# A change to a kernel

A Trainium2 kernel in raw Bass. Each change is traced through the code before it is run; then its result is given, and at the end why.

## The inputs

From the reference program:

~~~python
kernel_name = 'mk_prb_d1_jaxref_r2_3a6c15'
~~~

The reference program's inputs, by name, type and shape:

~~~text
L0_attn_x: float32 [4, 2048, 512]
L0_attn_Wqkv: float32 [512, 1536]
L0_attn_conv_w: float32 [512, 32, 4]
L0_attn_conv_b: float32 [512]
L0_attn_null_k: float32 [1, 1, 512]
L0_attn_null_v: float32 [1, 1, 512]
L0_attn_W_out: float32 [512, 512]
L0_attn_b_out: float32 [512]
L0_ffn_router_w: float32 [64, 512]
L0_ffn_e_bias: float32 [64]
L0_ffn_gate_w: float32 [64, 512, 256]
L0_ffn_up_w: float32 [64, 512, 256]
L0_ffn_down_w: float32 [64, 256, 512]
L0_ffn_sh_gate_w: float32 [512, 1024]
L0_ffn_sh_up_w: float32 [512, 1024]
L0_ffn_sh_down_w: float32 [1024, 512]
~~~

## The kernel

This version passes the check below. Parts that the changes do not touch are left out, as marked.

~~~python
from contextlib import ExitStack
import numpy as np
import concourse.bass as bass
from concourse import mybir
F32 = mybir.dt.float32
F32R = mybir.dt.float32r
BF16 = mybir.dt.bfloat16
I32 = mybir.dt.int32
ALU = mybir.AluOpType
ACT = mybir.ActivationFunctionType
AX = mybir.AxisListType.X
P = 128
BATCH, SEQ, DIM = 4, 2048, 512
TOK = BATCH * SEQ
HEADS, DH, CF = 16, 32, 4
NC = SEQ // CF
DC = DIM // P
HPC = P // DH
EXPERTS, TOPK, GROUPS, TOPG = 64, 8, 8, 4
# ... lines 20 to 24 left out
TB = 512
TPB = TB // P
NSTEP = TOK // TB
NTILE = TOK // P
CPB = TB // CF
RB = 256
RT = RB // P
# ... lines 32 to 35 left out
def hold(eng, sem, value, passed):
    eng.wait_ge(sem, value)
    eng.sem_inc(passed, 1)
class Steps:
    def __init__(self, eng, sem, base, passed=None):
        self.eng, self.sem, self.base, self.passed, self.n = eng, sem, base, passed, 0
# ... lines 42 to 47 left out
    def hold(self):
        hold(self.eng, self.sem, self.base + self.n, self.passed)
def opener(nc, ctx, tag=""):
    def sb(name, shape, dt=F32):
        return ctx.enter_context(nc.sbuf_tensor(tag + name, shape, dt))
# ... lines 53 to 67 left out
SLOTS = 12
HALF = HSH // 2
HJ = HALF // P
KM = 3 * DH + 2 * HPC
KN = KM + 2 * HPC
NG = NTILE // 4
GU_UNITS = 3
GOPS = 13
class Early:
    def __init__(self, nc, ctx):
        sb, _, sem = opener(nc, ctx, "ab_")
        self.q = sb("q", [KN, HPC, QC], F32R)
        self.kc = sb("kc", [KM, HPC, NC], F32R)
        self.vc = sb("vc", [P, NC // P, P])
# ... lines 82 to 84 left out
        self.head_rows = sb("head_rows", [KM, HPC])
        self.mask = sb("mask", [P, NC])
        self.ident = sb("ident", [P, P])
        self.raw = sb("raw", [P, 2 * DC * P])
        self.heads_in = sem("heads_in")
        self.loaded = sem("loaded")
    def load(self, sp, t, scratch):
        sp.dma_start(self.head_rows[3 * DH:KM, :], t["head_rows"]).then_inc(self.heads_in, 16)
        sp.dma_start(scratch[0:KN, 0, 0:P], t["null_heads"]).then_inc(self.heads_in, 16)
        sp.dma_start(self.mask[:, :], t["key_mask"]).then_inc(self.loaded, 16)
        sp.dma_start(self.nullv[:, :], t["null_v_col"]).then_inc(self.loaded, 16)
        for i, part in enumerate(("hi", "hi", "lo")):
            sp.dma_start(self.q[i * DH:(i + 1) * DH, :, :].bitcast(F32),
# ... lines 98 to 104 stand in the diff
                         src[:, 0:P].rearrange("(k p) n -> p k n", p=P)).then_inc(self.loaded, 16)
    def place_heads(self, dve, kc):
        return dve.tensor_copy(kc[3 * DH:KM, :, :], self.head_rows[3 * DH:KM, :, None].broadcast_to([2 * HPC, HPC, NC]))
    def prepare(self, dve, scratch):
# ... lines 109 to 118 stand in the diff
        sb, ps, sem = opener(nc, ctx)
        wraw = [sb(f"a_wraw{i}", [P, DC, DIM]) for i in range(2)]
# ... lines 121 to 129 stand in the diff
        trif = sb("a_trif", [P, P])
        tri = sb("a_tri", [P, P], BF16)
        ones = sb("a_ones", [P, P], BF16)
        before = sb("a_before", [P, GROUPS, GROUPS])
        mhalf = sb("a_mhalf", [P, TPB])
        x = sb("a_x", [P, TPB, DIM])
        xn = sb("a_xn", [P, TPB, DIM])
        xT = sb("a_xT", [P, DC, TB])
        xT_hi = sb("a_xT_hi", [P, DC, TB], F32R)
        xT_lo = sb("a_xT_lo", [P, DC, TB], F32R)
        qs = sb("a_qs", [P, DC, TB])
# ... lines 141 to 148 stand in the diff
        ve = sb("a_ve", [P, TPB])
        y0 = sb("a_y0", [P, TPB])
        ya = sb("a_ya", [P, TPB])
        yb = sb("a_yb", [P, TPB])
        rstd = sb("a_rstd", [P, TPB])
# ... lines 154 to 183 left out
        bank = [ps(f"a_bank{i}", [P, 512]) for i in range(8)]
# ... lines 185 to 188 left out
        late_w_in = sem("a_late_w_in")
# ... lines 190 to 192 left out
        passed = t["passed"]
# ... lines 194 to 210 left out
        kc_out = sem("a_kc_out")
        vc_out = sem("a_vc_out")
# ... lines 213 to 215 left out
        spare_zeroed = sem("a_spare_zeroed")
        spare_out = sem("a_spare_out")
        blank_ready = sem("a_blank_ready")
        cnt_out = sem("a_cnt_out")
        filled = {k: sem(f"a_filled_{k}") for k in A_PER}
# ... lines 221 to 227 stand in the diff
            def load_x(s):
                sp.dma_start(x[:, :, :], t["x"][bass.ds(s * TB, TB), :].rearrange("(i p) c -> p i c", p=P))\
                    .then_inc(x_in, 16)
            def load_wq(i):
# ... lines 232 to 239 stand in the diff
            sp.dma_start(wrt[:, :, 0:EXPERTS], t["router_t"].rearrange("(k p) n -> p k n", p=P)).then_inc(w_in, 16)
# ... lines 241 to 247 stand in the diff
                hold(sp, xn_ready, (s + 1) * TPB, passed)
                if not last:
                    load_x(s + 1)
                sp.dma_start(t["xn"][bass.ds(s * TB, TB), :].rearrange("(i p) c -> p i c", p=P), xn[:, :, :])\
                    .then_inc(xn_out, 16)
            def step(s, ahead, last):
                if not ahead:
                    sp.wait_ge(q_out, 32 * s)
                    sp.wait_ge(kc_out, 32 * s)
                    sp.wait_ge(vc_out, 16 * s)
                    sp.wait_ge(wq_lo_ready, 3)
                    early.load(sp, t, wraw[0])
                hold(sp, xT_lo_ready, (s + 1) * DC, passed)
                for dst, src in ((t["xT_hi"], xT_hi), (t["xT_lo"], xT_lo)):
                    sp.dma_start(dst[:, :, bass.ds(s * TB, TB)].rearrange("c p n -> p c n"), src[:, :, :].bitcast(F32))\
                        .then_inc(xT_out, 16)
                if ahead:
                    next_x(s + 1, last)
                hold(sp, q_split, s * 2 + 2, passed)
                for dst, src in ((t["q_lo"], qs[:, :, :]), (t["q_hi"], q_hi[:, :, :].bitcast(F32))):
# ... lines 268 to 274 stand in the diff
                hold(sp, emptied["pos"], nth("pos", s, 0), passed)
                sp.dma_start(t["pos"][:, bass.ds(s * TPB * EXPERTS, TPB * EXPERTS)],
                             posm[:, :, :].rearrange("p a e -> p (a e)")).then_inc(pos_out, 16)
                hold(sp, w8_ready, s + 1, passed)
                sp.dma_start(t["w8"][:, bass.ds(s * TPB * TOPK, TPB * TOPK)], w8[:, :, :].rearrange("p a k -> p (a k)"))\
                    .then_inc(w8_out, 16)
            sp.wait_ge(spare_zeroed, 1)
            for dst in (t["xn"], t["base0"]):
                sp.dma_start(dst[TOK:TOK + P, :], spare[:, :]).then_inc(spare_out, 16)
            def clear(s):
                sp.dma_start(t["base1"][bass.ds(s * TB, TB), :].rearrange("(i p) c -> p i c", p=P),
                             spare[:, None, :].broadcast_to([P, TPB, DIM])).then_inc(spare_out, 16)
            sp.dma_start(t["base1"][TOK:TOK + P, :], spare[:, :]).then_inc(spare_out, 16)
# ... lines 288 to 300 left out
            sp.wait_ge(early.loaded, 16 * 11)
        @block.gpsimd
        def _(pool):
            pool.memset(blank[:, :, 1], 0).then_inc(blank_ready, 1)
            pool.iota(blank[:, :, 0], pattern=[[0, NCOL]], base=TOK, channel_multiplier=1).then_inc(blank_ready, 1)
            pool.wait_ge(w_in, 16 * NLOADS)
            def inv_sqrt(s):
                pool.wait_ge(var_ready, s + 1)
                pool.tensor_tensor(y0[:, :], ve[:, :], mhalf[:, :], ALU.pow).then_inc(pow_ready, 1)
            def split(ready, count, x, hi, done, s):
                hold(pool, ready, count, passed)
                pool.tensor_copy(hi[:, :, :], x[:, :, :]).then_inc(done, 1)
                pool.wait_ge(done, s * 2 + 1)
                pool.tensor_tensor(x[:, :, :], x[:, :, :], hi[:, :, :].bitcast(F32), ALU.subtract).then_inc(done, 1)
# ... lines 315 to 323 left out
        def _(act):
            def turned(s):
                for k in range(DC):
                    act.wait_ge(filled["xT"], nth("xT", s, k))
                    act.copy(xT[:, k, :], bank[k][:, :]).then_inc(emptied["xT"], 1)
            def split_x(s, first):
                if not first:
                    act.wait_ge(filled["qkv"], nth("qkv", s - 1, 11))
                    act.wait_ge(xT_out, 32 * s)
                act.wait_ge(emptied["xT"], nth("xT", s, DC - 1))
                for k in range(DC):
                    act.copy(xT_hi[:, k, :], xT[:, k, :]).then_inc(xT_hi_ready, 1)
            def step(s, first, last):
                act.wait_ge(filled["router"], nth("router", s, 0))
# ... lines 338 to 341 left out
                tiles = slice(s * TPB, (s + 1) * TPB) if isinstance(s, int) else bass.ds(s * TPB, TPB)
                act.copy(early.s_null[:, tiles, :], routed[:, :, EXPERTS:ROUTED]).then_inc(emptied["router"], 1)
                for i in range(12):
                    if i == 8 and not last:
                        turned(s + 1)
                    act.wait_ge(filled["qkv"], nth("qkv", s, i))
                    src = bank[RING_BANK[("qkv", i)]]
                    if i == 0 and not first:
                        act.wait_ge(q_out, 32 * s)
                    if i < 4:
                        act.copy(qs[:, i, :], src[:, :]).then_inc(emptied["qkv"], 1)
                    else:
                        dst = ks if i < 8 else vs
                        act.copy(dst[:, i % 4, :, :], src[:, :].rearrange("p (j c) -> p c j", c=CF))\
                            .then_inc(emptied["qkv"], 1)
                if not last:
                    split_x(s + 1, False)
# ... lines 359 to 368 stand in the diff
            act.wait_ge(w_in, 16 * NLOADS)
            turned(0)
            split_x(0, True)
            act.wait_ge(wq_in[2], 16)
            act.copy(wq_hi[:, :, 2 * DIM:3 * DIM], wraw[0][:, :, :]).then_inc(wq_hi_ready, 1)
# ... lines 374 to 378 left out
        def _(dve):
# ... lines 380 to 383 left out
            def layernorm(s, st, first):
# ... lines 385 to 401 left out
                if not first:
                    dve.wait_ge(filled["xT"], 4 * s)
# ... lines 404 to 407 left out
            def split_x(s):
                for k in range(DC):
                    dve.wait_ge(xT_hi_ready, nth("xT", s, k))
# ... lines 411 to 476 left out
            def pick(s, st, first):
# ... lines 478 to 489 left out
                for k in range(0, TOPK, 2):
# ... lines 491 to 499 left out
                    st.hold()
                dve.sem_inc(w8_ready, 1)
            def step(s, first, last):
                st = Steps(dve, dve_done, s * STEP_MARKS + LN_MARKS + 3, passed)
                if not last:
                    layernorm(s + 1, st, False)
                route(s, st, first)
# ... lines 507 to 517 stand in the diff
                    ptmp[:, :, :], pb[:, 0:TPB * EXPERTS].rearrange("p (a e) -> p a e", a=TPB), 1.0,
                    carry[:, None, :].broadcast_to([P, TPB, EXPERTS]), ALU.add, ALU.add))
                st.wait()
                st.mark(dve.tensor_tensor(posm[:, :, :], ptmp[:, :, :], sel[:, :, :], ALU.mult))
                st.mark(dve.tensor_tensor(carry[:, :], carry[:, :], pb[:, TPB * EXPERTS:(TPB + 1) * EXPERTS], ALU.add))
                st.wait()
                dve.sem_inc(emptied["pos"], 1)
                if last:
# ... lines 526 to 530 left out
            dve.wait_ge(w_in, 16 * NLOADS)
            s0 = Steps(dve, dve_done, 0, passed)
# ... lines 533 to 544 left out
            dve.tensor_reduce(wrt[:, :, EXPERTS:ROUTED], null_terms.rearrange("p k (h d) -> p k h d", d=DH), AX, ALU.add)\
# ... lines 546 to 555 left out
        @block.tensor
        def _(pe):
            def bank_free(kind, i, s, first):
                g = RING.index((kind, i))
                if g >= 4:
# ... lines 561 to 567 stand in the diff
                for k in range(DC):
                    if not first:
# ... lines 570 to 575 stand in the diff
            def step(s, first, last):
                b = bank_free("router", 0, s, first)
                pe.wait_ge(emptied["xT"], nth("xT", s, DC - 1))
                if first:
                    pe.wait_ge(null_w_ready, 1)
                for i in range(TPB):
                    for k in range(DC):
                        last_i = pe.matmul(b[:, i * ROUTED:(i + 1) * ROUTED], xT[:, k, i * P:(i + 1) * P], wrt[:, k, :],
                                           start=k == 0, stop=k == DC - 1)
                last_i.then_inc(filled["router"], 1)
                for m in range(12):
                    b = bank_free("qkv", m, s, first)
# ... lines 588 to 591 left out
                    cols = slice(m * P, (m + 1) * P)
                    for k in range(DC):
                        for n, (wt, xt) in enumerate(((wq_hi, xT_hi), (wq_hi, xT_lo), (wq_lo, xT_hi))):
                            last_i = pe.matmul(b[:, :], wt[:, k, cols], xt[:, k, :], start=k == 0 and n == 0,
                                               stop=k == DC - 1 and n == 2)
# ... lines 597 to 618 stand in the diff
                    dst = b[:, i * EXPERTS:(i + 1) * EXPERTS]
                    for n in range(min(i + 1, TPB)):
# ... lines 621 to 626 stand in the diff
            step(0, True, False)
            with pe.Fori(1, NSTEP - 1) as s:
                step(s, False, False)
            step(NSTEP - 1, False, True)
def stage_b(nc, t, early):
    ctx = ExitStack()
    with ctx:
        sb, ps, sem = opener(nc, ctx, "b_")
        q = [early.q] + [sb(f"q{r}", [KN, HPC, QC], F32R) for r in range(1, 3)]
        kc = [early.kc, sb("kc1", [KM, HPC, NC], F32R)]
        vc = [early.vc, sb("vc1", [P, NC // P, P])]
        null_heads, nullv, mask, ident = early.null_heads, early.nullv, early.mask, early.ident
        ones = sb("ones", [P, DH])
        mx = sb("mx", [P, QTC, HPC])
        nm = sb("nm", [P, QTC, KN], F32R)
        d_null = sb("d_null", [P, QTC, HPC])
# ... lines 643 to 661 left out
        pos = [sb(f"pos{r}", [P, 4, EXPERTS]) for r in range(2)]
# ... lines 663 to 688 left out
        kv_in = [sem(f"kv_in{r}") for r in range(2)]
# ... lines 690 to 772 left out
        def _(sp):
            def load_q(u):
# ... lines 775 to 779 left out
                for i, part in enumerate(("q_hi", "q_hi", "q_lo")):
                    sp.dma_start(q[r][i * DH:(i + 1) * DH, :, :].bitcast(F32),
                                 t[part][c, :, lo_:lo_ + QC].rearrange("(h r) n -> r h n", r=DH)).then_inc(q_in[r], 16)
            def load_kv(g):
                r, b, c = g % 2, g // DC, g % DC
                if g >= 2:
                    sp.wait_ge(t_filled, t_null((g - 1) * NCH - 1) + 1)
# ... lines 787 to 794 stand in the diff
            def load_raw(i):
                r = raw[i % 2]
                hf, j = i // 6, i % 6
                if i >= 2:
                    sp.wait_ge(w_lo_ready, i - 1)
                if j < HJ:
                    cols = slice(hf * HALF + j * P, hf * HALF + (j + 1) * P)
                    for a, src in enumerate((t["sh_gate"], t["sh_up"])):
                        sp.dma_start(r[:, a * DC * P:(a + 1) * DC * P].rearrange("p (k n) -> p k n", k=DC),
                                     src[:, cols].rearrange("(k p) n -> p k n", p=P)).then_inc(raw_in[i % 2], 16)
# ... lines 805 to 808 left out
            def load_xT(s):
# ... lines 810 to 812 left out
                for dst, src in ((xT_hi, t["xT_hi"]), (xT_lo, t["xT_lo"])):
                    sp.dma_start(dst[:, :, :].bitcast(F32), src[:, :, cols].rearrange("c p n -> p c n")).then_inc(xT_in, 16)
            def load_x(s):
                rows = slice(s % NSTEP * TB, (s % NSTEP + 1) * TB)
# ... lines 817 to 820 left out
            def store_x(s):
                rows = slice(s % NSTEP * TB, (s % NSTEP + 1) * TB)
                sp.wait_ge(y_emptied, TPB * (s + 1))
                sp.dma_start(t["base0"][rows, :].rearrange("(i p) c -> p i c", p=P), x[:, :, :]).then_inc(base_out, 16)
# ... lines 825 to 830 left out
            def load_group(g):
# ... lines 832 to 835 left out
                sp.dma_start(pos[r][:, :, :].rearrange("p a e -> p (a e)"), t["pos"][:, cols]).then_inc(group_in[r], 16)
            sp.sem_inc(q_in[0], 48)
            sp.sem_inc(kv_in[0], 64)
# ... lines 839 to 885 left out
        def _(pool):
# ... lines 887 to 893 left out
            def mask_diagonal(u):
                for h in range(HPC):
                    pool.wait_ge(t_emptied, t_index(u, u % NCH, h) + 1)
                    pool.affine_select(p_diag[:, h, :], p_diag[:, h, :], [[1, QC]], ALU.is_ge, 0.0, base=1 - CF,
                                       channel_multiplier=-CF).then_inc(masked, 1)
# ... lines 899 to 904 left out
            for u in range(NU):
# ... lines 906 to 908 left out
                g, part = (u - 1) // GU_UNITS - 1, (u - 1) % GU_UNITS
# ... lines 910 to 916 left out
        def _(act):
            def split_w(i):
# ... lines 919 to 924 left out
                act.copy(chunk((wgu_hi, wd_hi), i), raw[i % 2][:, :]).then_inc(w_hi_ready, 1)
# ... lines 926 to 929 left out
            def exponent(u, kt, h):
                i, n = t_index(u, kt, h), u % NCH
                act.wait_ge(t_filled, i + 1)
                if kt == n:
                    dst = p_diag
# ... lines 935 to 940 left out
                else:
                    c = past_index(u, kt)
                    dst = p_past[c % 2]
# ... lines 944 to 946 left out
                act.activation(dst[:, h, :], ps_t[i % 2][:, :], ACT.Exp, scale=SCALE).then_inc(t_emptied, 1)
# ... lines 948 to 960 left out
            def split_h(s, j):
# ... lines 962 to 964 left out
                act.copy(hT_hi[:, j, :], hT[:, :]).then_inc(h_hi_ready, 1)
# ... lines 966 to 998 left out
        def _(dve):
# ... lines 1000 to 1048 left out
            def invert(u, i):
                dve.wait_ge(den_ready, u + 1)
                part = den[:, i * P:(i + 1) * P]
# ... lines 1052 to 1072 left out
            def group(g, e):
                r = g % 2
                done = g * GOPS + e
# ... lines 1076 to 1142 left out
            for u in range(NU):
                s, gate = steps(u)
                for k in range(SLOTS):
# ... lines 1146 to 1189 left out
                    g, part = (u - 1) // GU_UNITS, (u - 1) % GU_UNITS
                    at = part * SLOTS + k
# ... lines 1192 to 1198 left out
        def _(pe):
# ... lines 1200 to 1210 left out
            def turn_max(u):
                pe.wait_ge(nm_ready, u + 1)
                pe.wait_ge(s_emptied, 16 * u + 15)
                for qt in range(QTC):
                    last = pe.transpose(s_bank(u, 16)[0:KN, qt * P:(qt + 1) * P], nm[:, qt, :].bitcast(F32), ident[:, :])
# ... lines 1216 to 1230 left out
            def values(u, kt):
                g, n = u // NCH, u % NCH
                if kt == n:
                    pe.wait_ge(masked, HPC * (u + 1))
                    src = p_diag
                    if u:
                        pe.wait_ge(od_emptied, u)
                else:
                    pe.wait_ge(t_emptied, t_index(u, kt, HPC - 1) + 1)
                    src = p_past[past_index(u, kt) % 2]
                first, stop = kt == n, kt == n - 1 or n == 0
                for h in range(HPC):
                    head = slice(h * DH, (h + 1) * DH)
                    last = pe.matmul(ps_o[head, :], vc[g % 2][:, kt, head], src[:, h, :], start=first, stop=stop)
                last.then_inc(pv_done, 1)
            def denominators(u):
# ... lines 1247 to 1253 left out
                src = p_sum if n else p_diag
                for h in range(HPC):
                    last = pe.matmul(ps_d[h * DH:(h + 1) * DH, :], ones[:, :], src[:, h, :], start=True, stop=True)
                last.then_inc(d_filled, 1)
            def gate_up(s, j, a, part):
                dst = ps_f[a]
# ... lines 1260 to 1273 left out
                for k in (2 * part, 2 * part + 1):
                    for n, (wt, xt) in enumerate(((wgu_hi, xT_hi), (wgu_hi, xT_lo), (wgu_lo, xT_hi))):
                        last = pe.matmul(dst[:, :], wt[:, j, a, k, :], xt[:, k, :], start=k == 0 and n == 0,
# ... lines 1277 to 1331 left out
        sb, _, sem = opener(nc, ctx, "ec_")
# ... lines 1333 to 1348 left out
        for dst, src in ((self.wout, t["wout_t"]), (self.dft, t["dft_d"])):
# ... lines 1350 to 1354 left out
        first, back = self.s[:, 0:quarter], self.s[:, quarter + 1:half + 1][:, ::-1]
# ... lines 1356 to 1370 left out
        for m, dst in enumerate(banks):
# ... lines 1372 to 1376 left out
        for m, src in enumerate(banks):
            act.wait_ge(self.w2_filled, m + 1)
            act.copy(self.w2[:, m, :], src[:, :]).then_inc(self.w2_ready, 1)
def stage_e(nc, t, ahead):
    ctx = ExitStack()
    with ctx:
        sb, ps, sem = opener(nc, ctx, "e_")
        HC = HID // P
        GU = 2 * DC * HID
        ident = sb("ident", [P, P])
# ... lines 1387 to 1405 left out
        rows = [sb(f"rows{s}", [P, RT, DIM]) for s in range(2)]
# ... lines 1407 to 1410 left out
        passed = t["passed"]
# ... lines 1412 to 1648 left out
        def _(pe):
            pe.sem_inc(y_filled, 4)
            pe.wait_ge(used_in, 32)
            def transposes(b, s, turn, first=False):
                hold(pe, gathered[s], (turn + 1) * 16 * RT, passed)
                for k in range(DC):
                    if k % 2 == 0 and not first:
                        pe.wait_ge(xT_lo_ready, b * 2 - 1 + k // 2)
                    for i in range(RT):
                        o = k % 2 * RB + i * P
                        last = pe.transpose(ps_t[k // 2][:, o:o + P], xg[s][:, i, k * P:(k + 1) * P], ident[:, :])
                    if k % 2:
                        last.then_inc(t_filled, 1)
            def gate_up(b, s):
                pe.wait_ge(gu_lo_ready, b + 1)
                pe.wait_ge(xT_lo_ready, b * 2 + 2)
                for kind, (dst, free, filled) in enumerate(((ps_g, g_emptied, g_filled), (ps_u, h_ready, u_filled))):
                    pe.wait_ge(free, b + 1)
                    for h in range(HC):
                        for k in range(DC):
                            w0, x0 = (kind * DC + k) * HID + h * P, k * RB
                            for n, (w, x) in enumerate(((wgu_hi, xT_hi), (wgu_hi, xT_lo), (wgu_lo, xT_hi))):
                                last = pe.matmul(dst[s][:, h * RB:(h + 1) * RB], w[s][:, w0:w0 + P], x[s][:, x0:x0 + RB],
                                                 start=k == 0 and n == 0, stop=k == DC - 1 and n == 2)
                    last.then_inc(filled, 1)
            def down(b, s):
                pe.wait_ge(d_lo_ready, b + 1)
                pe.wait_ge(h_lo_ready, b + 1)
                for i in range(RT):
                    pe.wait_ge(y_emptied, b * 2 + i + 1)
                    for h in range(HC):
                        h0 = h * RB + i * P
                        for n, (x, w) in enumerate(((hT_hi, wd_hi), (hT_hi, wd_lo), (hT_lo, wd_hi))):
                            last = pe.matmul(ps_y[i][:, :], x[s][:, h0:h0 + P], w[s][:, h * DIM:(h + 1) * DIM],
# ... lines 1683 to 1704 left out
def stage_c(nc, t, ahead):
    ctx = ExitStack()
    with ctx:
        sb, ps, sem = opener(nc, ctx, "c_")
        HALF_T = SEQ // 2
        Q4 = SEQ // 4
        HT = Q4 // P
        NCOS, NSIN = DIM // 2 + 1, DIM // 2 - 1
        MB = SEQ // 4 // P
        RING = 6
# ... lines 1715 to 1731 left out
        last = fold[0][0:1, :, :, :].rearrange("p a k n -> p (a k) n")
        bank = [ps(f"bank{i}", [P, 512]) for i in range(8)]
# ... lines 1734 to 1767 left out
        def unit(n):
            m, v, b = n // U, n // BATCH % 2, n % BATCH
            k1 = [b * SEQ + (m * P + p) * 2 + v for p in (0, P - 1)]
            rows = P - 1 if (m, v) == (0, 0) else P
# ... lines 1772 to 1780 left out
        def _(sp):
# ... lines 1782 to 1786 left out
            def load_rows(n):
                e = n % RING
                rows, a, b = unit(n)
# ... lines 1790 to 1792 left out
                else:
                    sp.wait_ge(out_done[e], stored(e, n // RING))
                for i, src in enumerate((t["base0"], t["base1"])):
                    o = i * 2 * DIM
                    sp.dma_start(cell[e][:, o:o + DIM], src[a, :]).then_inc(rows_in[e], 16)
                    sp.dma_start(cell[e][:, o + DIM:o + 2 * DIM], src[b, :]).then_inc(rows_in[e], 16)
# ... lines 1799 to 1819 left out
            for b in range(BATCH):
                row = b * SEQ + MID_ROW
                for i, src in enumerate((t["base0"], t["base1"])):
                    sp.dma_start(last[0:1, i * BATCH + b, :], src[row:row + 1, :]).then_inc(last_in, 16)
            for n in range(NU_):
                rows, a, b = unit(n)
# ... lines 1826 to 1831 left out
                else:
# ... lines 1833 to 1836 left out
                    sp.dma_start(t["out"][hi, :], down(n)[most:rows, :]).then_inc(out_done[e], 16)
# ... lines 1838 to 1840 left out
            for b in range(BATCH):
                row = b * SEQ + MID_ROW
                sp.dma_start(t["out"][row:row + 1, :], last[0:1, b, :]).then_inc(last_done, 16)
            for e in range(RING):
                sp.wait_ge(out_done[e], stored(e, len(range(e, NU_, RING))))
            sp.wait_ge(last_done, 16 * BATCH)
        @block.gpsimd
        def _(pool):
            for n in range(NU_):
                e = n % RING
                pool.wait_ge(rows_in[e], 64 * (n // RING + 1))
# ... lines 1852 to 1858 left out
        def _(pe):
            def bias_row():
                pe.wait_ge(const_in, 16 * 5)
                for k in range(DC):
                    last_i = pe.matmul(bank[4][DH:DH + 1, 0:NCOS], bcol[:, k:k + 1], dft[:, k, 0:NCOS], start=k == 0,
                                       stop=k == DC - 1)
                last_i.then_inc(bias_filled, 1)
            def project(b, v):
                for i in range(HT):
                    n = (b * 2 + v) * HT + i
                    dst = bank[n % 4]
                    if n >= 4:
                        pe.wait_ge(y_emptied, n - 3)
                    for part, c0, c1 in ((0, 0, NCOS), (1, NCOS, DIM)):
                        if i == 0:
                            pe.wait_ge(fold_ready[v], (b * DC + DC - 1) * 2 + part + 1)
                        for k in range(DC):
                            last_i = pe.matmul(dst[:, c0:c1], fold[v][:, part, k, i * P:(i + 1) * P], w2[:, k, c0:c1],
                                               start=k == 0, stop=k == DC - 1)
                    last_i.then_inc(y_filled, 1)
# ... lines 1879 to 1885 left out
            for k in range(DC):
                last_i = pe.matmul(bank[4][0:BATCH, 0:NCOS], mid[:, k, :], w2[:, k, 0:NCOS], start=k == 0, stop=k == DC - 1)
            last_i.then_inc(mid_filled, 1)
            def turn_rows(n):
# ... lines 1890 to 1892 left out
                pe.matmul(bank[n % 2][:, :], flip[:, :], turned[n % 2][:, :], start=True, stop=True).then_inc(r_filled, 1)
            pe.wait_ge(y_emptied, 2 * BATCH * HT)
            for n in range(NU_):
                m, v, b = n // U, n // BATCH % 2, n % BATCH
                dst = bank[4 + n % 4]
# ... lines 1898 to 1903 left out
                for a, c0, c1 in ((0, 0, NCOS), (1, NCOS, DIM)):
                    for k in range(HT):
                        last_i = pe.matmul(dst[:, c0:c1], tab[m][:, 2 * v + a, k, :], y[v][:, b * HT + k, c0:c1], start=k == 0,
                                           stop=k == HT - 1 and bool(a or v))
                    if not a and not v:
                        last_i = pe.matmul(dst[:, c0:c1], alt[:, b if m else BATCH + b, :], y_mid[:, :], start=False, stop=True)
                last_i.then_inc(pq_filled, 1)
# ... lines 1911 to 1913 left out
            for b in range(BATCH):
                pe.wait_ge(p_emptied, NU_)
                dst = bank[4 + b]
                for k in range(HT):
                    pe.matmul(dst[0:1, 0:NCOS], alt_p[:, :], y[0][:, b * HT + k, 0:NCOS], start=k == 0, stop=False)
                last_i = pe.matmul(dst[0:1, 0:NCOS], alt_last[:, b:b + 1], y_mid[:, :], start=False, stop=True)
            last_i.then_inc(last_filled, 1)
        @block.scalar
        def _(act):
            for n in range(2 * BATCH * HT):
# ... lines 1924 to 1930 left out
                act.copy(y[v][:, b * HT + i, :], bank[n % 4][:, :]).then_inc(y_emptied, 1)
            act.wait_ge(mid_filled, 1)
            act.copy(y_mid[0:BATCH, :], bank[4][0:BATCH, 0:NCOS]).then_inc(mid_emptied, 1)
            for n in range(NU_):
# ... lines 1935 to 1937 left out
                act.copy(qs[n % 2][:, 1:1 + NSIN], bank[4 + n % 4][:, NCOS:DIM]).then_inc(q_emptied, 1)
        @block.vector
        def _(dve):
            dve.memset(y_mid[:, :], 0.0)
            dve.memset(d[:, HALF_T:], 0.0)
            for r in range(2):
                last_i = dve.memset(qs[r][:, :], 0.0)
            last_i.then_inc(zeroed, 1)
            def sums(b):
                for k in range(DC):
# ... lines 1948 to 1950 left out
                    dve.wait_ge(att_in[i % RING], 16 * (i // RING + 1))
# ... lines 1952 to 1986 left out
            def rows_down(n):
                dve.wait_ge(r_filled, n + 1)
                dve.tensor_tensor(down(n), down(n), bank[n % 2][:, :], ALU.add).then_inc(out_ready, 1)
# ... lines 1990 to 1996 left out
            for b in range(BATCH):
                src = bank[4 + b]
                dve.tensor_tensor(last[:, b, 0:NCOS], last[:, b, 0:NCOS], src[0:1, 0:NCOS], ALU.add)
                last_i = dve.tensor_tensor(last[:, b, NCOS:DIM], last[:, b, NCOS:DIM], src[0:1, 1:1 + NSIN][:, ::-1], ALU.add)
            last_i.then_inc(last_ready, 1)
def internal(nc):
    def d(name, shape, dt=F32):
# ... lines 2004 to 2010 stand in the diff
def layout(L0_attn_x, L0_attn_Wqkv, L0_attn_conv_w, L0_attn_conv_b, L0_attn_null_k, L0_attn_null_v, L0_attn_W_out,
           L0_attn_b_out, L0_ffn_router_w, L0_ffn_e_bias, L0_ffn_gate_w, L0_ffn_up_w, L0_ffn_down_w, L0_ffn_sh_gate_w,
           L0_ffn_sh_up_w, L0_ffn_sh_down_w):
    def a(v):
        return np.ascontiguousarray(np.asarray(v, dtype=np.float32))
# ... lines 2016 to 2029 stand in the diff
        alt[b, :, b] = np.where(np.arange(P) % 2, -1.0, 1.0)
        alt_last[b, b] = 1
    alt[DH, 1, :, 0] = 1
    tt = np.arange(SEQ // 4 + 1, dtype=np.float64)[:, None]
    k1 = np.arange(SEQ // 2, dtype=np.float64)[None, :]
    ang = 2 * np.pi * ((tt * k1) % SEQ) / SEQ
    cos_t, sin_t = np.cos(ang), np.sin(ang)
    sin_t[-1] /= 2
    n4 = SEQ // 4
    trig = np.stack([cos_t[:n4, 0::2], sin_t[:n4, 0::2], cos_t[:n4, 1::2], sin_t[1:, 1::2]])
    trig = trig.reshape(4, n4 // P, P, n4 // P, P).transpose(3, 2, 0, 1, 4)
    late = np.where(np.arange(P)[:, None] >= CF * np.arange(P // CF)[None, :] + CF - 1, 0.0, -BIG)
    ee = np.arange(DIM, dtype=np.float64)[:, None]
# ... lines 2043 to 2050 stand in the diff
        b_out_col=np.ascontiguousarray(a(L0_attn_b_out).reshape(DC, P).T),
        router_t=np.ascontiguousarray(a(L0_ffn_router_w).T), e_bias_row=rows(L0_ffn_e_bias), e_number_row=rows(np.arange(1, EXPERTS + 1)),
        gate_w=a(L0_ffn_gate_w), up_w=a(L0_ffn_up_w), down_w=a(L0_ffn_down_w),
        sh_gate=a(L0_ffn_sh_gate_w), sh_up=a(L0_ffn_sh_up_w), sh_down=a(L0_ffn_sh_down_w),
        ident=np.eye(P, dtype=np.float32), tri=np.triu(np.ones((P, P), np.float32), 1), ones=np.ones((P, P), np.float32),
        before=np.ascontiguousarray(np.broadcast_to(np.tril(np.ones((GROUPS, GROUPS), np.float32), -1), (P, GROUPS, GROUPS))),
        bidx=np.arange(3 * P, dtype=np.float32).reshape(P, 3),
        mhalf=np.full((P, TPB), -0.5, np.float32),
        trig=np.ascontiguousarray(trig).astype(np.float32), alt=alt.reshape(DH + 1, 2 * BATCH, P), alt_last=alt_last,
        alt_p=np.where(np.arange(P) % 2, -1.0, 1.0).astype(np.float32)[:, None],
        flip=np.ascontiguousarray(np.eye(P, dtype=np.float32)[::-1]), dft_d=dft_d)
# ... lines 2062 to 2082 left out
~~~

## The check

Each version is built for the chip and then run in the instruction-level simulator with its race detector on. The run must end, and the outputs must be finite and agree with the reference within bounds. A version can fail by a data race, a semaphore race, a deadlock, NaN or inf, wrong values, a read of memory that it has not written, or a refusal by the build. The simulator fills memory that was never written with NaN and refuses most reads of bytes that still belong to an earlier tile.

## Change 1, to the kernel above

~~~diff
--- before.py
+++ after.py
@@ -98,7 +98,7 @@
                          t["q_" + part][0, :, 0:QC].rearrange("(h r) n -> r h n", r=DH)).then_inc(self.loaded, 16)
         for i, part in enumerate(("hi", "lo", "hi")):
             sp.dma_start(self.kc[i * DH:(i + 1) * DH, :, :].bitcast(F32),
-                         t["kc_" + part][0, :, 0:NC].rearrange("(h r) n -> r h n", r=DH)).then_inc(self.loaded, 16)
+                         t["kc_" + part][0:DH, :, 0:NC]).then_inc(self.loaded, 16)
         sp.dma_start(self.vc[:, :, :], t["vc"][0:NC, 0:P].rearrange("(n p) d -> p n d", p=P)).then_inc(self.loaded, 16)
         for a, src in enumerate((t["sh_gate"], t["sh_up"])):
             sp.dma_start(self.raw[:, a * DC * P:(a + 1) * DC * P].rearrange("p (k n) -> p k n", k=DC),
@@ -109,10 +109,11 @@
         dve.wait_ge(self.heads_in, 32)
         self.place_heads(dve, self.kc)
         dve.tensor_copy(self.null_heads[:, :], scratch[0:KN, 0, 0:P])
-RING = ([("router", 0)] + [("qkv", i) for i in range(12)] + [("kc", 0), ("vc", 0), ("pos", 0)])
+RING = ([("router", 0)] + [("qkv", i) for i in range(12)] + [("pos", 0), ("vc", 0)])
 RING_BANK = {g: 4 + i % 4 for i, g in enumerate(RING)}
+RING_LAST = {b: g for g, b in RING_BANK.items()}
 ROUTED = EXPERTS + HEADS
-A_PER = {"xT": 4, "router": 1, "qkv": 12, "kc": 1, "vc": 1, "pos": 1}
+A_PER = {"xT": 4, "router": 1, "qkv": 12, "kc": 1, "vt": 1, "vc": 1, "pos": 1}
 def stage_a(nc, t, early):
     ctx = ExitStack()
     with ctx:
@@ -121,9 +122,8 @@
         wq_hi = sb("a_wq_hi", [P, DC, 3 * DIM], F32R)
         wq_lo = sb("a_wq_lo", [P, DC, 3 * DIM], F32R)
         wrt = sb("a_wrt", [P, DC, ROUTED])
-        wconv = sb("a_wconv", [P, DC, CF, P])
-        kbias = sb("a_kbias", [P, DC])
-        vbias = sb("a_vbias", [P, DIM])
+        wconv = sb("a_wconv", [P, DC, CF, DH])
+        bias = sb("a_bias", [P, HPC])
         ebias = sb("a_ebias", [P, EXPERTS])
         number = sb("a_number", [P, EXPERTS])
         ident = early.ident
@@ -141,8 +141,9 @@
         q_hi = sb("a_q_hi", [P, DC, TB], F32R)
         ks = sb("a_ks", [P, DC, CF, CPB])
         vs = sb("a_vs", [P, DC, CF, CPB])
-        kcs = sb("a_kcs", [P, DC, CPB])
-        kc_hi = sb("a_kc_hi", [P, DC, CPB], F32R)
+        kcs = sb("a_kcs", [P, HPC, CPB])
+        kc_hi = sb("a_kc_hi", [P, HPC, CPB], F32R)
+        vT = sb("a_vT", [P, HPC, CPB])
         vcs = sb("a_vcs", [P, DIM])
         stats = sb("a_stats", [P, TPB, 6])
         mv = sb("a_mv", [P, TPB, 2])
@@ -221,7 +222,7 @@
         emptied = {k: sem(f"a_emptied_{k}") for k in A_PER}
         def nth(kind, step, i):
             return step * A_PER[kind] + i + 1
-        NLOADS = 10
+        NLOADS = 9
         block = ctx.enter_context(nc.Block())
         @block.sync
         def _(sp):
@@ -232,8 +233,8 @@
                 sp.dma_start(wraw[i % 2][:, :, :],
                              t["wqkv"][:, i * DIM:(i + 1) * DIM].rearrange("(k p) n -> p k n", p=P)).then_inc(wq_in[i], 16)
             load_x(0)
-            for dst, src in ((ident, t["ident"]), (trif, t["tri"]), (mhalf, t["mhalf"]), (kbias, t["conv_b_col"]),
-                             (vbias, t["conv_b_row"]), (ebias, t["e_bias_row"]), (number, t["e_number_row"])):
+            for dst, src in ((ident, t["ident"]), (trif, t["tri"]), (mhalf, t["mhalf"]), (bias, t["conv_b_col"]),
+                             (ebias, t["e_bias_row"]), (number, t["e_number_row"])):
                 sp.dma_start(dst[:, :], src).then_inc(w_in, 16)
             sp.dma_start(before[:, :, :], t["before"]).then_inc(w_in, 16)
             sp.dma_start(sel[:, :, :].rearrange("p a e -> p (a e)")[:, 0:P], t["ones"]).then_inc(w_in, 16)
@@ -241,7 +242,7 @@
             load_wq(0)
             sp.dma_start(null_row, t["null_k_row"]).then_inc(null_in, 16)
             load_wq(1)
-            sp.dma_start(wconv[:, :, :, :], t["conv_bd"]).then_inc(late_w_in, 16)
+            sp.dma_start(wconv[:, :, :, :], t["conv_w"]).then_inc(late_w_in, 16)
             sp.wait_ge(wq_lo_ready, 1)
             load_wq(2)
             def next_x(s, last):
@@ -268,7 +269,7 @@
                     sp.dma_start(dst[:, :, bass.ds(s * TB, TB)].rearrange("c p n -> p c n"), src).then_inc(q_out, 16)
                 hold(sp, kc_split, s * 2 + 2, passed)
                 for dst, src in ((t["kc_lo"], kcs[:, :, :]), (t["kc_hi"], kc_hi[:, :, :].bitcast(F32))):
-                    sp.dma_start(dst[:, :, bass.ds(s * CPB, CPB)].rearrange("c p n -> p c n"), src).then_inc(kc_out, 16)
+                    sp.dma_start(dst[:, :, bass.ds(s * CPB, CPB)], src).then_inc(kc_out, 16)
                 clear(s)
                 hold(sp, emptied["vc"], nth("vc", s, 0), passed)
                 sp.dma_start(t["vc"][bass.ds(s * CPB, CPB), :], vcs[:, :]).then_inc(vc_out, 16)
@@ -359,10 +360,21 @@
                 act.wait_ge(filled["kc"], nth("kc", s, 0))
                 if not first:
                     act.wait_ge(kc_out, 32 * s)
-                for k in range(DC):
-                    last_i = act.activation(kcs[:, k, :], bank[RING_BANK[("kc", 0)]][:, k * CPB:(k + 1) * CPB], ACT.Identity,
-                                            bias=kbias[:, k:k + 1])
+                for h in range(HPC):
+                    last_i = act.activation(kcs[:, h, :], bank[h][:, 0:CPB], ACT.Identity, bias=bias[:, h:h + 1])
                 last_i.then_inc(emptied["kc"], 1)
+                act.wait_ge(filled["vt"], nth("vt", s, 0))
+                if not first:
+                    act.wait_ge(filled["vc"], nth("vc", s - 1, 0))
+                for h in range(HPC):
+                    last_i = act.activation(vT[:, h, :], bank[h][:, CPB:2 * CPB], ACT.Identity, bias=bias[:, h:h + 1])
+                last_i.then_inc(emptied["vt"], 1)
+                act.wait_ge(filled["vc"], nth("vc", s, 0))
+                if not first:
+                    act.wait_ge(vc_out, 16 * s)
+                act.copy(vcs[:, :].rearrange("p (k h o) -> p h k o", k=DC, h=HPC),
+                         bank[RING_BANK[("vc", 0)]][:, :].rearrange("p (h k o) -> p h k o", h=HPC, k=DC))\
+                    .then_inc(emptied["vc"], 1)
             for i in range(2):
                 act.wait_ge(wq_in[i], 16)
                 act.copy(wq_hi[:, :, i * DIM:(i + 1) * DIM], wraw[i][:, :, :]).then_inc(wq_hi_ready, 1)
@@ -507,11 +519,6 @@
                 pick(s, st, first)
                 if not last:
                     split_x(s + 1)
-                dve.wait_ge(filled["vc"], nth("vc", s, 0))
-                if not first:
-                    dve.wait_ge(vc_out, 16 * s)
-                dve.tensor_tensor(vcs[:, :], bank[RING_BANK[("vc", 0)]][:, :], vbias[:, :], ALU.add)\
-                    .then_inc(emptied["vc"], 1)
                 dve.wait_ge(filled["pos"], nth("pos", s, 0))
                 pb = bank[RING_BANK[("pos", 0)]]
                 st.mark(dve.scalar_tensor_tensor(
@@ -561,7 +568,7 @@
                     k, o = RING[g - 4]
                     pe.wait_ge(emptied[k], nth(k, s, o))
                 elif not first:
-                    k, o = RING[g + len(RING) - 4]
+                    k, o = RING_LAST[RING_BANK[(kind, i)]]
                     pe.wait_ge(emptied[k], nth(k, s - 1, o))
                 return bank[RING_BANK[(kind, i)]]
             def transposes(s, first):
@@ -570,6 +577,9 @@
                         pe.wait_ge(emptied["xT"], nth("xT", s - 1, k))
                     if k == 0:
                         pe.wait_ge(xn_ready, TPB * (s + 1))
+                        if not isinstance(s, int) or s > 1:
+                            pe.wait_ge(emptied["kc"], nth("kc", s - 2, 0))
+                            pe.wait_ge(emptied["vt"], nth("vt", s - 2, 0))
                     for i in range(TPB):
                         last_i = pe.transpose(bank[k][:, i * P:(i + 1) * P], xn[:, i, k * P:(k + 1) * P], ident[:, :])
                     last_i.then_inc(filled["xT"], 1)
@@ -597,22 +607,18 @@
                     last_i.then_inc(filled["qkv"], 1)
                     if m == 7 and not last:
                         transposes(s + 1, False)
-                b = bank_free("kc", 0, s, first)
-                pe.wait_ge(emptied["qkv"], nth("qkv", s, 7))
+                pe.wait_ge(emptied["xT"], nth("xT", s if last else s + 1, DC - 1))
                 if first:
                     pe.wait_ge(late_w_in, 16)
-                for k in range(DC):
+                for kind, src, done, at in (("kc", ks, 7, 0), ("vt", vs, 11, CPB)):
+                    pe.wait_ge(emptied["qkv"], nth("qkv", s, done))
                     for c in range(CF):
-                        last_i = pe.matmul(b[:, k * CPB:(k + 1) * CPB], wconv[:, k, c, :], ks[:, k, c, :], start=c == 0,
-                                           stop=c == CF - 1)
-                last_i.then_inc(filled["kc"], 1)
-                b = bank_free("vc", 0, s, first)
-                pe.wait_ge(emptied["qkv"], nth("qkv", s, 11))
-                for k in range(DC):
-                    for c in range(CF):
-                        last_i = pe.matmul(b[:, k * P:(k + 1) * P], vs[:, k, c, :], wconv[:, k, c, :], start=c == 0,
-                                           stop=c == CF - 1)
-                last_i.then_inc(filled["vc"], 1)
+                        for k in range(DC):
+                            for h in range(HPC):
+                                head = slice(h * DH, (h + 1) * DH)
+                                last_i = pe.matmul(bank[h][k * DH:(k + 1) * DH, at:at + CPB], wconv[head, k, c, :],
+                                                   src[head, k, c, :], start=c == 0, stop=c == CF - 1)
+                    last_i.then_inc(filled[kind], 1)
                 b = bank_free("pos", 0, s, first)
                 pe.wait_ge(route_ready, s + 1)
                 for i in range(TPB + 1):
@@ -621,6 +627,11 @@
                         last_i = pe.matmul(dst, (tri if n == i else ones)[:, :], selb[:, n, :], start=n == 0,
                                            stop=n == min(i + 1, TPB) - 1)
                 last_i.then_inc(filled["pos"], 1)
+                b = bank_free("vc", 0, s, first)
+                pe.wait_ge(emptied["vt"], nth("vt", s, 0))
+                for h in range(HPC):
+                    last_i = pe.transpose(b[:, h * P:(h + 1) * P], vT[:, h, :], ident[:, :])
+                last_i.then_inc(filled["vc"], 1)
             pe.wait_ge(w_in, 16 * NLOADS)
             pe.wait_ge(const_ready, 1)
             transposes(0, True)
@@ -787,8 +798,7 @@
                     sp.wait_ge(pv_done, pv_first((g - 1) * NCH))
                 for i, part in enumerate(("kc_hi", "kc_lo", "kc_hi")):
                     sp.dma_start(kc[r][i * DH:(i + 1) * DH, :, :].bitcast(F32),
-                                 t[part][c, :, b * NC:(b + 1) * NC].rearrange("(h r) n -> r h n", r=DH))\
-                        .then_inc(kv_in[r], 16)
+                                 t[part][c * DH:(c + 1) * DH, :, b * NC:(b + 1) * NC]).then_inc(kv_in[r], 16)
                 sp.dma_start(vc[r][:, :, :],
                              t["vc"][b * NC:(b + 1) * NC, c * P:(c + 1) * P].rearrange("(n p) d -> p n d", p=P))\
                     .then_inc(kv_in[r], 16)
@@ -2004,7 +2014,7 @@
         return nc.dram_tensor(f"mid_{name}", shape, dt, kind="Internal").ap()
     return dict(
         xn=d("xn", (TOK + P, DIM)), q_hi=d("q_hi", (DC, P, TOK)), q_lo=d("q_lo", (DC, P, TOK)),
-        kc_hi=d("kc_hi", (DC, P, TOK // CF)), kc_lo=d("kc_lo", (DC, P, TOK // CF)), vc=d("vc", (TOK // CF, DIM)),
+        kc_hi=d("kc_hi", (P, HPC, TOK // CF)), kc_lo=d("kc_lo", (P, HPC, TOK // CF)), vc=d("vc", (TOK // CF, DIM)),
         xT_hi=d("xT_hi", (DC, P, TOK)), xT_lo=d("xT_lo", (DC, P, TOK)), base0=d("base0", (TOK + P, DIM)), base1=d("base1", (TOK + P, DIM)), w8=d("w8", (P, NTILE * TOPK)), pos=d("pos", (P, NTILE * EXPERTS)),
         cnt=d("cnt", (P, EXPERTS)), ids=d("ids", (NSLOT, 2), I32), blk=d("blk", (1, 3 * P), I32), used=d("used", (1, 3), I32),
         attT=d("attT", (DC, P, TOK)), passed=nc.alloc_semaphore("passed"))
@@ -2016,14 +2026,11 @@
     def rows(v):
         return np.ascontiguousarray(np.broadcast_to(a(v).reshape(1, -1), (P, a(v).size)))
     conv = a(L0_attn_conv_w).reshape(DC, HPC, DH, DH, CF)
-    conv_bd = np.zeros((P, DC, CF, P), np.float32)
     head_rows = np.zeros((2, HPC, HPC), np.float32)
     null_heads = np.zeros((2, HPC, HPC, DH), np.float32)
     alt = np.zeros((DH + 1, 2, BATCH, P), np.float32)
     alt_last = np.zeros((DH + 1, BATCH), np.float32)
     for h in range(HPC):
-        s = slice(h * DH, (h + 1) * DH)
-        conv_bd[s, :, :, s] = conv[:, h].transpose(2, 0, 3, 1)
         head_rows[:, h, h] = 1
         null_heads[:, h, h] = 1
     for b in range(BATCH):
@@ -2043,8 +2050,9 @@
     angd = 2 * np.pi * ((ee * np.arange(DIM // 2 + 1)[None, :]) % DIM) / DIM
     dft_d = np.concatenate([np.cos(angd), np.sin(angd[:, 1:DIM // 2])], axis=1).astype(np.float32)
     return dict(
-        x=a(L0_attn_x).reshape(TOK, DIM), wqkv=a(L0_attn_Wqkv), conv_bd=conv_bd,
-        conv_b_col=np.ascontiguousarray(a(L0_attn_conv_b).reshape(DC, P).T), conv_b_row=rows(L0_attn_conv_b),
+        x=a(L0_attn_x).reshape(TOK, DIM), wqkv=a(L0_attn_Wqkv),
+        conv_w=np.ascontiguousarray(conv.transpose(1, 3, 0, 4, 2).reshape(P, DC, CF, DH)),
+        conv_b_col=np.ascontiguousarray(a(L0_attn_conv_b).reshape(DC, HPC, DH).transpose(0, 2, 1).reshape(P, HPC)),
         null_k_row=rows(L0_attn_null_k), head_rows=head_rows.reshape(2 * HPC, HPC),
         null_heads=np.concatenate([np.zeros((KM, P), np.float32), null_heads.reshape(2 * HPC, P)]), key_mask=np.concatenate([np.zeros((P, NC - P // CF)), late], 1).astype(np.float32),
         null_v_col=np.ascontiguousarray(a(L0_attn_null_v).reshape(DC, P).T), wout_t=np.ascontiguousarray(a(L0_attn_W_out).T),
~~~

### Trace

1. The hunks, in order.
- `Early.load` and `load_kv`: kc loads slice rows of a new DRAM layout.
- `RING` drops `("kc",0)` and ends `pos, vc`; `RING_LAST` is new; `A_PER` gains `"vt"`.
- `wconv` shrinks to [P, DC, CF, DH]; `kbias` and `vbias` become `bias` [P, HPC]; `kcs` and `kc_hi` become [P, HPC, CPB]; `vT` is new.
- `NLOADS` goes from 10 to 9 with one load removed; `conv_bd` becomes `conv_w`; the kc store loses its rearrange.
- ACT evacuates kc from `bank[h][:, 0:CPB]`, vt from `bank[h][:, CPB:2*CPB]`, and vc from the ring bank.
- DVE loses the vc add.
- PE: `bank_free` uses `RING_LAST`; `transposes` waits on `emptied["kc"]` and `emptied["vt"]`; the conv becomes 32×32 tiled matmuls into banks 0–3; vc is formed by transposes of `vT`.
- DRAM `kc_hi` and `kc_lo` become (P, HPC, TOK//CF); the host builds `conv_w` and `conv_b_col`.

2. Loads on `w_in`. Six in the loop, plus `before`, `ones` and `router_t`, make 9, so `16 * NLOADS` = 144 is right. SBUF use falls: `wconv` goes from 8192 to 2048 bytes per partition and `vbias` (2048) goes, while `vT` adds 2048.

3. The ring has 15 entries with bank 4 + i % 4. Router is in 4, qkv0 in 5, qkv1 in 6, qkv2 in 7, qkv11 (i=12) in 4, pos (i=13) in 5 and vc (i=14) in 6. `RING_LAST` gives 4→qkv11, 5→pos, 6→vc, 7→qkv10. So router waits on qkv11 of s−1, qkv0 on pos, qkv1 on vc and qkv2 on qkv10. Pos waits on `RING[9]` = qkv8 (bank 5), and vc on `RING[10]` = qkv9 (bank 6). Each wait names the previous user of the same bank.

4. Banks 0–3 now hold both the xT transposes and the conv. Is xT evacuated before the conv writes? In step s, `transposes(s + 1)` fills them at m == 7. The conv waits on `emptied["xT"]` ≥ `nth("xT", s+1, 3)`, which is 8 for s=0, 36 for s=7 and 64 for s=15 (`last`, its own index). That value is the fourth `turned` copy, so the order holds.

5. Do the next transposes overwrite conv results that are still unread? `transposes(T)` runs in step T−1, and the previous conv was step T−2. The waits are `nth("kc", T-2, 0)` = T−1 and the same for vt. T=1 has no earlier conv and is skipped by `s > 1`. T=2 is symbolic and waits for 1; T=15 waits for 14. ACT raises these at the end of its step T−2 without needing anything from PE step T−1, so no cycle forms there.

6. PE against ACT inside banks 0–3. The PE loop is `for kind, src, done, at in (("kc", ks, 7, 0), ("vt", vs, 11, CPB))`. After the 64 kc matmuls, `last_i.then_inc(filled["kc"], 1)` fires. The vt pass has one wait, `pe.wait_ge(emptied["qkv"], nth("qkv", s, done))`, which is 12 for s=0. It then writes `bank[h][k*32:(k+1)*32, 128:256]` for every h and k, that is all four quadrants of banks 0–3.

7. ACT in the same step finishes the qkv11 copy (raising `emptied["qkv"]` to 12), runs `split_x(1)`, and then waits on `filled["kc"]` ≥ 1. It next reads `bank[h][:, 0:CPB]` on all 128 partitions for h = 0..3. Does anything order these reads with the vt matmuls?
- The vt matmuls wait on `emptied["qkv"]` = 12, which ACT raises before the kc reads, so it says nothing about them.
- PE does not wait on `emptied["kc"]` until `transposes(s + 2)`, one step later.
- ACT waits on `filled["vt"]` only after `last_i.then_inc(emptied["kc"], 1)`.
- `split_x(s+1)` waits on `filled["qkv"]`, `xT_out` and `emptied["xT"]`; none follows the vt matmuls.
- The `kc_out` wait is skipped for s=0 and later refers to step s−1.

8. The columns are disjoint, 0:128 against 128:256, but the bank and the quadrants are the same. The Trainium skill, "PSUM — Partial Sum Buffer", states that a TensorE write and a ScalarE read of one bank × quadrant collide even at different addresses, and that PSUM is to be guarded by bank × quadrant. The kc reads and the vt writes are therefore an unordered pair in each of banks 0–3, from step 0 onward and in every step through 15. This is a PSUM bank conflict. Lines 338–341 come before the qkv loop on ACT and cannot supply the order.

9. Accumulation flags in the conv. With c outermost, 16 groups are open at once, one per (bank h, quadrant k). A `start=True` clears bits only in its own bank and quadrant, so the groups are independent. The vt `start` clears the bits over the finished kc columns but leaves their data. Each row tile h (operands at partition 32h) writes its own bank h, so no two row tiles share a bank during the conv. Both operands start at partition h·32, and the output starts at k·32, each one of 0/32/64/96. The Trainium skill, "TensorE: Matmul & The Clock Gate", lists those starts as allowed, while also noting a hardware bug for quadrant 3 in its bus table; no refusal follows from the printed lines.

10. Values. `conv.transpose(1,3,0,4,2)` gives [h, in, k, c, out], the same axis roles as `conv[:, h].transpose(2,0,3,1)` in the old block form. The output lands at partition k·32+o of bank h. `conv_b_col` is (k, o) × h, which matches `bias[:, h:h+1]`. `kcs` [(k o), h, n] is stored as is, and `t[part][c*DH:(c+1)*DH]` returns [r, h, n] for chunk c, the shape `kc` held before. Transposing `vT[:, h, :]` gives [n, (k o)] at columns h·128. The ACT copy maps (h k o) to (k h o), which is channel k·128 + h·32 + o.

11. New SBUF hazards. `vT` is written by ACT after `filled["vt"]` and, for s>0, after `filled["vc"]` of s−1; PE reads it after `emptied["vt"]`. `vcs` keeps the `filled["vc"]` and `vc_out` waits that left DVE with the removed add. `vs` is rewritten by ACT in step s+1 after its wait on `filled["vt"]` of step s, and `ks` after `filled["kc"]`.

12. Deadlock. PE issues pos before vc and waits on `route_ready`, while ACT waits on `filled["vc"]`. DVE's step s needs `xn_out` or `xT_hi_ready` of earlier points, and ACT's `split_x(s+1)` comes before its vc wait. SP's `hold` on `emptied["vc"]` precedes its pos store, and the `vc_out` wait refers to step s−1. The bodies of `route` and `pick` are left out; the printed lines form no cycle.

13. Weighing. Counts, ring banks, layouts and SBUF waits close. The one open fault is from steps 6–8: ACT's reads of `bank[h][:, 0:CPB]` and PE's vt writes to `bank[h][..., CPB:2*CPB]` share bank and quadrant, with no semaphore between them on any schedule, first at s=0. The version would pass only if disjoint columns of one bank went unflagged. The forecast is a data race of the PSUM bank conflict kind.

Verdict before the run: it fails with a data race (chance of passing: 22 in 100).

### Result

The version failed with a data race.

~~~text
PsumBankConflict: PSUM bank conflict (core 0): Activation READ(a_bank0) and the earlier PE WRITE(a_bank0) both use PSUM bank 0, partitions 0-31, and nothing orders them: the earlier instruction is PE instruction #257 and engine Activation is only synchronized with PE instructions through #256.
Prior Instruction I-1395 :  PE Matmult wait:S[a_emptied_qkv]>=12 out=[dt.float32@a_bank0_set+128:[[512, 32], [1, 128]]] in=[dt.float32@a_vs_set:[[2048, 32], [1, 128]], dt.float32@a_wconv_set:[[512, 32], [1, 32]]] start_tensor_calc=True stop_tensor_calc=False tile_size=(32, 32) tile_position=(0, 0) 
Current Instruction I-349 : ACT Activation wait:S[a_filled_kc]>=1 out=[dt.float32@a_kcs_set:[[512, 128], [1, 128]]] in=[dt.float32@a_bank0_set:[[512, 128], [1, 128]], dt.float32@a_bias_set:[[4, 128], [1, 1]], 1, 0] func=ActivationFunctionType.Identity 
~~~

## Trying a fix

Step 7 already found this fault. Instruction #257, I-1395, is the first vt matmul into `a_bank0` at +128, released by `a_emptied_qkv` >= 12; I-349 is ACT's kc read, whose wait on `filled["kc"]` covers PE only through #256. The vt pass needs `emptied["kc"]` of its step.

~~~diff
--- before.py
+++ after.py
@@ -613,4 +613,6 @@
                 for kind, src, done, at in (("kc", ks, 7, 0), ("vt", vs, 11, CPB)):
                     pe.wait_ge(emptied["qkv"], nth("qkv", s, done))
+                    if kind == "vt":
+                        pe.wait_ge(emptied["kc"], nth("kc", s, 0))
                     for c in range(CF):
                         for k in range(DC):
~~~

The last kc read raises `emptied["kc"]` to s + 1, so the vt writes follow all four reads in banks 0 to 3. The next kc pass already follows the vt reads through PE's wait before the vc transposes. ACT needs only finished qkv work, `filled["kc"]` and earlier stores, so no cycle shows. The remaining risk is a fault in a left-out line or in the tiled matmuls that this conflict hid. Chance of passing: 84 in 100.

The patched version passed the check.

The run confirms that ACT's kc reads and the vt writes were the fault and that nothing was hidden behind them; the patched version was not run on a chip. The patch cures the fault and gives up the overlap of the vt matmuls with the kc reads. A wait on `filled["vt"]` before the kc reads would order the pair from the other side. "ACT needs only" omits `split_x(s + 1, False)`, which waits on `xT_out` for the same step's stores.

## Why change 1 failed

The deciding rule comes from the Trainium skill, "PSUM — Partial Sum Buffer": two engines on one bank × quadrant collide even at disjoint columns. Before the change, kc and vc had ring banks 5 and 6, so the writes of the second result shared no bank with the reads of the first.

On a chip the harm comes whenever the two overlap (not run): that page reports status 1004 and mostly wrong data for colliding reads.

The trace in hindsight. Steps 6 to 8 decided it, and they hold. The message settles the doubt of step 13: disjoint columns of one bank are flagged. The patched version keeps the tiles at partition 96, so the doubt of step 9 is settled for the build and the simulator; the chip is not run. Step 12 rested on left-out lines (`route`, `pick`); the patched version ran to its end with one more wait on TensorE, so no deadlock was hidden there. Step 8 set aside the lines left out of ScalarE's `step` by their position. The trace named no second fault, and the run showed none.

To carry over. When a change packs two results into different columns of one PSUM bank and they share a quadrant, check that the reader of the first waits for the last TensorE write of the second, or that those writes wait for the reader. The guard goes by bank × quadrant, not by address.
